# A change to a kernel

A Trainium2 kernel in raw Bass. Each change is traced through the code before it is run; then its result is given, and at the end why.

## The kernel

This version passes the check below. Parts that the changes do not touch are left out, as marked.

~~~python
from contextlib import ExitStack
import concourse.bass as bass
# ... lines 3 to 8 stand in the diff
AX = mybir.AxisListType
P = 128
UP = 2 * P
TAPS = 12
# ... lines 13 to 19 left out
def build(nc, x, bias, up_filter, dn_filter, ln1_w, ln1_b, pw1_w, pw1_b, dw_w, dw_b, sca_w, sca_b,
          pw2_w, pw2_b, ln2_w, ln2_b, pw3_w, pw3_b, pw4_w, pw4_b, beta1, beta2, out):
    B, C, H, W = x.shape
    assert (C, H, W) == (64, P, P) and tuple(up_filter.shape) == (TAPS, TAPS)
    IMGS = B * C
    STEPS = IMGS // 2
    HW = H * W
    HALF = HW // 2
    CHUNK_ROWS = 16
    CHUNKS = H // CHUNK_ROWS
    BLOCK_ROWS = 4
    BLOCKS = CHUNK_ROWS // BLOCK_ROWS
    N = BLOCK_ROWS * W
    TAIL = HALF // N
    l0_out = nc.dram_tensor("l0_out", [IMGS, H, W], F32, kind="Internal").ap()
    x_rows = x.rearrange("b c h w -> h (b c) w")
    l0_rows = l0_out.rearrange("n h w -> h n w")
    l0_half = l0_out.rearrange("n (s r) w -> s n (r w)", s=2)
    out_half = out.rearrange("b c (s r) w -> s (b c) (r w)", s=2)
    with ExitStack() as ctx:
        def sb(name, shape, dt=F32):
            return ctx.enter_context(nc.sbuf_tensor(name, shape, dt))
# ... lines 42 to 50 stand in the diff
        fits = sb("fits", [P, 4])
        is_rank1 = sb("is_rank1", [P, 1], I32)
# ... lines 53 to 55 left out
        gate = sb("gate", [P, HALF])
        split = sb("split", [P, 2, CHUNK_ROWS + 2, W + 2], F32R)
        paired = sb("paired", [P, 2, CHUNK_ROWS + 2, W + 2], F32R)
# ... lines 59 to 64 stand in the diff
                            for s in range(2))
        used = {}
        def work(home, pattern, **dims):
# ... lines 68 to 70 left out
            at = used.get(id(home), 0)
# ... lines 72 to 93 left out
        y2 = work(res_home, "p (s m w) -> p s m w", s=2, m=4, w=W)
        rawc = sb("rawc", [P, 2, CHUNK_ROWS + 2, W])
        masked2 = rawc[:, :, :, :].rearrange("p s r w -> p (s r w)")[:, 0:PAIRS * UP].rearrange(
# ... lines 97 to 122 stand in the diff
        wbd3_b = sb("wbd3_b", [P, 2, P])
        wbd4 = sb("wbd4", [P, P])
# ... lines 125 to 131 left out
        stats1 = sb("stats1", [P, TAIL, 6])
# ... lines 133 to 143 left out
        tap_index = sem("tap_index")
# ... lines 145 to 147 left out
        consts_ready = sem("consts_ready")
# ... lines 149 to 151 left out
        x_biased = sem("x_biased")
# ... lines 153 to 165 left out
        y_stored = [sem(f"y_stored{i}") for i in range(2)]
# ... lines 167 to 171 left out
        g_biased = sem("g_biased")
# ... lines 173 to 180 left out
        res_landed = [sem(f"res_landed{i}") for i in range(4)]
        stage_landed = [sem(f"stage_landed{i}") for i in range(2)]
# ... lines 183 to 188 stand in the diff
        split_done = sem("split_done")
        conv_done = sem("conv_done")
        tgate_ready = sem("tgate_ready")
        gate_done = sem("gate_done")
        bn1_done = sem("bn1_done")
        ln_chain = sem("ln_chain")
        stats_made = sem("stats_made")
        sp_waited = sem("sp_waited")
# ... lines 197 to 200 left out
        ln1_ready = sem("ln1_ready")
# ... lines 202 to 226 left out
        def each_step(eng, step, lags):
            def live(g):
                return [0 <= g - lag < STEPS for lag in range(lags)]
            for g in range(8):
                step(g, g // 2, g % 4, live(g))
            with eng.Fori(2, STEPS // 4) as i:
                for k in range(4):
                    step(i * 4 + k, i * 2 + k // 2, k, [True] * lags)
            for g in range(STEPS, STEPS + lags - 1):
                step(g, g // 2, g % 4, live(g))
        UNITS = IMGS // 4
# ... lines 238 to 245 left out
        def by_rank(eng, separable, general):
            eng.wait_ge(rank_known, 1)
            flag = eng.value_load(is_rank1[0:1, 0:1], min_val=0, max_val=1)
            with eng.If(flag > 0):
                separable()
            with eng.Else():
                general()
# ... lines 253 to 262 left out
        SLOTS = CHUNKS * BLOCKS
        PW2_AT = 1
        LN2_AT = PW2_AT + TAIL // 2
        FFN_AT = LN2_AT + 3
        BN1_AT = BLOCKS
# ... lines 268 to 273 stand in the diff
        def _(sp):
            for f, src in enumerate((up_filter, dn_filter)):
                sp.dma_start(filt[:, f, :, :].rearrange("p a b -> p (a b)"),
# ... lines 277 to 279 left out
            def load(u, slot, wait):
                if wait:
                    sp.wait_ge(x_biased, u - 1)
                sp.dma_start(raw[:, slot, :, :], x_rows[:, bass.ds(u * 4, 4), :]).then_inc(x_landed[slot], 16)
# ... lines 284 to 289 stand in the diff
                    load(u, u % 2, u >= 2)
                    if u >= AHEAD:
                        store(u - AHEAD, u % 2)
                with sp.Fori(3, UNITS // 2) as i:
# ... lines 294 to 299 stand in the diff
                    sp.wait_ge(y_stored[slot], 16 * (UNITS // 2))
            def general():
                def unit(u, slot, now, before):
                    if now:
                        if not (isinstance(u, int) and u < 2):
                            sp.wait_ge(g_biased, u - 1)
                        sp.dma_start(raw2[:, slot, :, :], x_rows[:, bass.ds(u * 4, 4), :]
                                     ).then_inc(g_landed[slot], 16)
                    if before:
                        sp.wait_ge(g_y_ready, u)
                        sp.dma_start(l0_rows[:, bass.ds(u * 4 - 4, 4), :], y2[:, 1 - slot, :, :]
                                     ).then_inc(g_stored[1 - slot], 16)
# ... lines 312 to 340 stand in the diff
                    sp.sem_inc(sp_waited, 1)
                for s in range(2):
                    sp.dma_start(res[64 * s:64 * s + 64, q * 4 * N:(q + 1) * 4 * N],
                                 l0_half[s, bass.ds(b * C, C), q * 4 * N:(q + 1) * 4 * N]
                                 ).then_inc(res_landed[q], 16)
            def store_out(b, q):
                slot = q % 2
                sp.wait_ge(outb_ready, b * TAIL + q * 2 + 2)
                sp.sem_inc(sp_waited, 1)
# ... lines 350 to 353 left out
            def batch(b, conv, tail, nxt):
                for c in range(CHUNKS):
# ... lines 356 to 362 left out
                    if c >= 4:
                        if tail:
                            store_out(b - 1, 2 * (c - 4))
# ... lines 366 to 377 stand in the diff
        @block.gpsimd
        def _(pool):
            for lo, n, base, step, per_row in ((0, UP, PAD_LO + 1, -1, 2), (UP, P, PAD_LO, -2, 1),
                                               (UP + P, P, P + PAD_LO, -2, 1)):
# ... lines 382 to 388 stand in the diff
            pool.memset(wbd4[:, :], 0.0).then_inc(tap_index, 1)
            pool.wait_ge(filt_landed, 48)
# ... lines 391 to 395 left out
            def separable():
                def unit(u, slot, now, before):
                    pool.wait_ge(x_landed[slot], (u - slot) * 8 + 16)
                    pool.tensor_tensor(biased[:, slot, :, :], raw[:, slot, :, :],
                                       bias_flat[:, bass.ds(u * 4, 4)].unsqueeze(2).to_broadcast([P, 4, W]),
                                       ALU.add).then_inc(x_biased, 1)
                    pool.wait_ge(x_hi_ready, u + 1)
                    pool.tensor_tensor(x_lo[:, slot, :, :], biased[:, slot, :, :], x_hi[:, slot, :, :],
                                       ALU.subtract).then_inc(x_split, 1)
                each_unit(pool, unit, False)
                pool.wait_ge(s4_done, STEPS)
            def general():
                pool.memset(x_pad[:, :, :, :], 0.0).then_inc(g_zeroed, 1)
                pool.memset(z_pad[:, :, :, :, :, :], 0.0).then_inc(g_zeroed, 1)
                pool.wait_ge(g_zeroed, 2)
                def unit(u, slot, now, before):
                    pool.wait_ge(g_landed[slot], (u - slot) * 8 + 16)
                    if not (isinstance(u, int) and u < 2):
                        pool.wait_ge(g_up_done, u * 4 - 4)
                    pool.tensor_tensor(x_pad[:, slot, :, 3:3 + W], raw2[:, slot, :, :],
                                       bias_flat[:, bass.ds(u * 4, 4)].unsqueeze(2).to_broadcast([P, 4, W]),
# ... lines 417 to 425 stand in the diff
                if c == 0:
                    lo = max(lo, 1)
                if c == CHUNKS - 1:
                    hi = min(hi, CHUNK_ROWS + 1)
                if piece == 0:
                    pool.wait_ge(split_hi, q + 1)
                pool.tensor_tensor(split[C:P, slot, lo:hi, 1:W + 1], rawc[C:P, slot, lo:hi, :],
                                   split[C:P, slot, lo:hi, 1:W + 1], ALU.subtract).then_inc(split_done, 1)
                pool.wait_ge(split_done, q * len(PIECES) + piece + 1)
            def tail_lo(source, hi_ready, n, slot, done):
                pool.wait_ge(hi_ready, n + 1)
# ... lines 437 to 442 stand in the diff
                for i in range(SLOTS):
                    if tail and i < TAIL // 2:
                        for j in (2 * i, 2 * i + 1):
                            tail_lo(gate[:, j * N:(j + 1) * N], gate_hi_ready, (b - 1) * TAIL + j, j % 4,
                                    gate_parts)
                    j = i - FFN_AT
# ... lines 449 to 458 stand in the diff
        @block.tensor
        def _(pe):
            def parts(t, a, lo, n):
                return t[:, a, lo:lo + n]
            def step(g, u, k, live):
# ... lines 464 to 487 left out
                if live[4]:
# ... lines 489 to 492 left out
                    acc = bank[3][:, :].rearrange("p (r m w) -> p r m w", r=2, m=2)
# ... lines 494 to 524 left out
            def separable():
                pe.wait_ge(bands_ready, 1)
                each_step(pe, step, 6)
            def general():
                pe.wait_ge(g_bands, 1)
                pe.wait_ge(g_zeroed, 2)
                def unit(u, slot, now, before):
                    if now:
                        pe.wait_ge(g_biased, u + 1)
                        for q in range(2):
                            for h in range(2):
                                acc = bank[2 * q + h]
# ... lines 537 to 539 left out
                                for t in taps:
                                    at = 3 + (t + q - 6) // 2
# ... lines 542 to 545 left out
                    if before:
# ... lines 547 to 550 left out
                        for t in range(PAIRS):
                            q = (t + 1) % 2
                            at = 3 + (t - 5 - q) // 2
                            for h in range(2):
                                mm = nc.tensor.matmul(bank[4][:, :], band2[:, t, UP + h * P:UP + (h + 1) * P],
                                                      z_pad[:, 1 - slot, q, h, :, at:at + W],
                                                      start=(n == 0), stop=(n == 2 * PAIRS - 1))
                                n += 1
# ... lines 559 to 566 stand in the diff
                if j == 0:
# ... lines 568 to 573 stand in the diff
                def window(tile, t):
                    lo = BLOCK_ROWS * j + t // 3
                    return tile[:, slot, lo:lo + BLOCK_ROWS, t % 3:t % 3 + W]
# ... lines 577 to 592 stand in the diff
                                          stop=(t == 8), skip_group_check=True)
                mm.then_inc(conv_done, 1)
            def swap_stats(n):
                pe.wait_ge(mv_ready, n + 1)
# ... lines 597 to 602 stand in the diff
                return nc.tensor.matmul(acc[:, :], w[:, 0, :], data[:, 1, :], start=False, stop=True)
            def pw2_block(b, j):
# ... lines 605 to 654 left out
        def _(act):
            def col_load(n, src, lo=0):
                for s in range(2):
                    act.dma_start(col[64 * s:64 * s + 64, n:n + 1], src[lo:lo + C, :]).then_inc(const_landed, 16)
# ... lines 659 to 673 left out
            for n, (src, rows) in enumerate(((pw1_w, P), (pw3_w, P), (pw2_w, C), (pw4_w, C), (sca_w, C))):
                for s in range(2):
                    act.dma_start(w_nat[0:rows, n, s, :], src[:, :]).then_inc(const_landed, 16)
            def step(g, u, k, live):
                if live[0] and k % 2 == 0:
                    act.wait_ge(x_biased, u + 1)
                    if not (isinstance(u, int) and u < 2):
                        act.wait_ge(s1_done, u * 2 - 2)
                    nc.scalar.activation(x_hi[:, k // 2, :, :], biased[:, k // 2, :, :],
                                         ACT.Copy).then_inc(x_hi_ready, 1)
                if live[2]:
# ... lines 685 to 688 left out
                    nc.scalar.activation(s1_hi[:, par, :, :].rearrange("p m u -> p (m u)"), bank[0][:, :],
                                         ACT.Copy).then_inc(s1_hi_ready, 1)
                if live[3]:
                    h, par = g - 3, (k - 3) % 2
                    for c in range(2):
# ... lines 694 to 696 left out
                        nc.scalar.activation(z[:, par, c, :, :].rearrange("p m u -> p (m u)"),
                                             bank[1 + c][:, :], ACT.Copy, scale=SLOPE).then_inc(z_scaled, 1)
                if live[4]:
# ... lines 700 to 703 left out
                    nc.scalar.activation(s3_hi[:, par, :, :].rearrange("p r n -> p (r n)"), bank[3][:, :],
                                         ACT.Copy).then_inc(s3_hi_ready, 1)
            def general():
                act.wait_ge(g_zeroed, 2)
                def unit(u, slot, now, before):
                    for n in range(4):
                        q, h = n // 2, n % 2
                        act.wait_ge(g_up_done, u * 4 + n + 1)
                        if n == 0 and not (isinstance(u, int) and u < 2):
                            act.wait_ge(g_down_done, u - 1)
                        nc.scalar.activation(z_pad[:, slot, q, h, :, 3:3 + W],
                                             bank[n][:, :].rearrange("p (m w) -> p m w", w=W),
                                             ACT.Copy, scale=SLOPE).then_inc(g_scaled, 1)
# ... lines 717 to 723 stand in the diff
                act.wait_ge(chunk_landed[slot], b * (16 * CHUNKS) + (c - slot) * 16 + 32)
                flat = rawc[:, slot, lo:hi, :].rearrange("p r w -> p (r w)")
                nc.scalar.activation(flat, flat, ACT.Identity, bias=ln1ab[:, 1:2],
                                     scale=ln1ab[:, 0:1]).then_inc(chunk_normed, 1)
            def pair_chunk(b, c):
                slot, q = c % 2, b * CHUNKS + c
                lo, hi = (1 if c == 0 else 0), CHUNK_ROWS + (1 if c == CHUNKS - 1 else 2)
                act.wait_ge(chunk_normed, q + 1)
                if not (isinstance(b, int) and b == 0 and c < 2):
# ... lines 733 to 738 stand in the diff
                if not (isinstance(b, int) and b == 0 and i < 2):
                    act.wait_ge(gate_done, n - 1)
                nc.scalar.activation(t_gate[:, i % 2, :], bank[i % 3][C:P, :], ACT.Identity,
                                     bias=col_o[C:P, 2:3]).then_inc(tgate_ready, 1)
# ... lines 743 to 745 left out
            def gate_hi(b, j):
                if j >= 4:
                    act.wait_ge(pw2_done, b * TAIL + j - 3)
                nc.scalar.activation(part[:, j % 4, 0, :], gate[:, j * N:(j + 1) * N],
                                     ACT.Copy).then_inc(gate_hi_ready, 1)
            def x2_hi(b, j):
# ... lines 752 to 754 left out
                nc.scalar.activation(part[:, j % 2, 0, :], res[:, j * N:(j + 1) * N],
                                     ACT.Copy).then_inc(x2_hi_ready, 1)
            def ffn_block(b, j):
# ... lines 758 to 769 left out
                if j < TAIL:
# ... lines 771 to 773 left out
                    nc.scalar.activation(part[:, 2 + j % 2, 0, :], gate2[:, j % 2, :],
                                         ACT.Copy).then_inc(gate2_hi_ready, 1)
# ... lines 776 to 782 stand in the diff
                        act.wait_ge(gate_done, b * SLOTS)
                    if tail and i < TAIL // 2:
                        for j in range(2):
# ... lines 786 to 793 stand in the diff
                    if conv:
                        gate_block(b, i)
# ... lines 796 to 800 left out
                        sqrt_var(ln2_index(b))
                    if tail and FFN_AT <= i < FFN_AT + TAIL + 2:
# ... lines 803 to 811 stand in the diff
            made = [0]
            def prep(ins):
                made[0] += 1
                ins.then_inc(dve_prep, 1)
                dve.wait_ge(dve_prep, made[0])
# ... lines 817 to 836 left out
            prep(nc.vector.scalar_tensor_tensor(
                out=resid[:, :, :, :].rearrange("p f a b -> p (f a b)"),
                in0=ratio[:, :, :, :].rearrange("p f a b -> p (f a b)"), scalar=RANK1_TOL,
                in1=resid[:, :, :, :].rearrange("p f a b -> p (f a b)"), op0=ALU.mult, op1=ALU.is_ge))
            prep(nc.vector.tensor_reduce(fits[:, 0:1], resid[:, :, :, :].rearrange("p f a b -> p (f a b)"),
# ... lines 842 to 848 stand in the diff
                        ins = nc.vector.tensor_scalar(masked[:, t, lo:hi], tap_of[:, lo:hi], float(t),
                                                      pairs[:, 2 * f + a, t:t + 1], ALU.is_equal, ALU.mult)
# ... lines 851 to 855 left out
            dve.sem_inc(bands_ready, 1)
# ... lines 857 to 861 left out
            for t in range(9):
                prep(nc.vector.tensor_scalar(masked[:, t, 0:P], w_nat[:, 0, :, :].rearrange("p a c -> p (a c)"),
                                             dwc[:, t:t + 1], None, ALU.mult))
                dve.sem_inc(taps_ready, 1)
# ... lines 866 to 868 left out
            for n, view in enumerate((dwc[:, 0:3], dwc[:, 6:9], dwc[:, 0:9:3], dwc[:, 2:9:3])):
                tap_sum(n, view)
# ... lines 871 to 876 stand in the diff
            dve.sem_inc(corr_ready, 1)
# ... lines 878 to 882 left out
            for dst, corners in ((edge_top, (4, 5)), (edge_bottom, (6, 7))):
                for at, n in zip((0, W - 1), corners):
                    prep(where(colsum[:, 0:1], n))
                    prep(nc.vector.tensor_tensor(dst[:, at:at + 1], dst[:, at:at + 1], colsum[:, 0:1], ALU.add))
# ... lines 887 to 902 stand in the diff
                    prep(nc.vector.tensor_copy(wbd3[lanes, o, own], bank[6][lanes, P + C * o:P + C * o + C]))
                prep(nc.vector.tensor_copy(wbd2[lanes, own], bank[6][lanes, 2 * P:2 * P + C]))
# ... lines 905 to 912 left out
            dve.sem_inc(consts_ready, 1)
            def step(g, u, k, live):
                if live[2]:
                    h, par = g - 2, k % 2
                    dve.wait_ge(s1_hi_ready, h + 1)
                    nc.vector.tensor_tensor(s1_lo[:, par, :, :].rearrange("p m u -> p (m u)"), bank[0][:, :],
                                            s1_hi[:, par, :, :].rearrange("p m u -> p (m u)"),
                                            ALU.subtract).then_inc(s1_out, 1)
                if live[3]:
                    h, par = g - 3, (k - 3) % 2
                    for c in range(2):
                        dve.wait_ge(z_scaled, h * 2 + 1 + c)
                        zc = z[:, par, c, :, :].rearrange("p m u -> p (m u)")
                        nc.vector.tensor_tensor(zc, zc, bank[1 + c][:, :], ALU.max).then_inc(z_ready, 1)
                if live[4]:
                    h, par = g - 4, k % 2
                    dve.wait_ge(s3_hi_ready, h + 1)
                    nc.vector.tensor_tensor(s3_lo[:, par, :, :].rearrange("p r n -> p (r n)"), bank[3][:, :],
                                            s3_hi[:, par, :, :].rearrange("p r n -> p (r n)"),
                                            ALU.subtract).then_inc(s3_out, 1)
                if live[5]:
                    h, kk = g - 5, (k - 5) % 4
                    slot, pos = kk // 2, 2 * (kk % 2)
                    dve.wait_ge(s4_done, h + 1)
                    if kk % 2 == 0 and not (isinstance(h, int) and h < 4):
                        dve.wait_ge(y_stored[slot], (h - kk) * 4)
                    nc.vector.tensor_copy(y[:, slot, pos:pos + 2, :].rearrange("p m w -> p (m w)"),
                                          bank[4][:, 0:2 * W]).then_inc(y_ready, 1)
            def general():
# ... lines 942 to 963 left out
                dve.sem_inc(g_bands, 1)
                def unit(u, slot, now, before):
# ... lines 966 to 972 left out
                    if before:
                        dve.wait_ge(g_down_done, u)
                        if not (isinstance(u, int) and u < 3):
                            dve.wait_ge(g_stored[1 - slot], (u + slot) * 8 - 16)
# ... lines 977 to 983 stand in the diff
                nc.vector.bn_aggr(mv[:, :], stats[:, :, :].rearrange("p a b -> p (a b)")).then_inc(mv_ready, 1)
            def norm_coefs(n, w, b_, ab, ready):
# ... lines 986 to 1003 left out
                dve.sem_inc(ready, 1)
# ... lines 1005 to 1011 stand in the diff
                slot, q = c % 2, b * CHUNKS + c
                lo, hi = (1 if c == 0 else 0), CHUNK_ROWS + (1 if c == CHUNKS - 1 else 2)
                if not (isinstance(b, int) and b == 0 and c < 2):
                    dve.wait_ge(conv_done, (q - 1) * BLOCKS)
                if c == 0:
                    nc.vector.memset(split[:, slot, 0, :].bitcast(F32), 0.0)
                    nc.vector.memset(paired[0:C, slot, 0, :].bitcast(F32), 0.0)
                if c == CHUNKS - 1:
# ... lines 1020 to 1025 stand in the diff
                                      rawc[C:P, slot, 1:hi, :]).then_inc(pair_bottom, 1)
            def gate_block(b, i, tail):
                n = b * SLOTS + i
                half, at = i // TAIL, i % TAIL
                dve.wait_ge(tgate_ready, n + 1)
                if tail and half == 0:
                    dve.wait_ge(gate_parts, (b - 1) * TAIL + at + 1)
                lanes = slice(64 * half, 64 * half + 64)
                nc.vector.scalar_tensor_tensor(
                    out=gate[lanes, at * N:(at + 1) * N], in0=bank[i % 3][0:C, :], scalar=col_o[0:C, 2:3],
                    in1=t_gate[:, i % 2, :], op0=ALU.add, op1=ALU.mult,
                    accum_out=gsum[lanes, at:at + 1]).then_inc(gate_done, 1)
            def pw2_pair(b, j0):
# ... lines 1039 to 1047 left out
                for j in (j0, j0 + 1):
                    dve.wait_ge(x2_ready, b * TAIL + j + 1)
                    nc.vector.bn_stats(stats2[:, j, :], res[:, j * N:(j + 1) * N]).then_inc(bn2_done, 1)
            def ffn_block(b, j):
# ... lines 1052 to 1062 left out
                if j < TAIL:
                    dve.wait_ge(tgate2_ready, n + 1)
                    dve.wait_ge(u1_done, n + 1)
                    if not (isinstance(b, int) and b == 0 and j < 2):
                        dve.wait_ge(gate2_parts, n - 1)
# ... lines 1068 to 1079 stand in the diff
                    if conv and i % BLOCKS == 0 and i < SLOTS - BLOCKS:
                        split_chunk(b, i // BLOCKS + 1)
                    if nxt and i == SPLIT_AT:
                        split_chunk(b + 1, 0)
                    if tail and i == 0:
# ... lines 1085 to 1090 left out
                        nc.vector.tensor_tensor(w2_part[:, 1, :], wbd2_b[:, :], w2_part[:, 0, :],
                                                ALU.subtract).then_inc(w2_ready, 1)
# ... lines 1093 to 1103 left out
                    if tail and i == LN2_AT + 2:
# ... lines 1105 to 1112 left out
                        nc.vector.tensor_tensor(w3_part[:, 1, :, :], wbd3_b[:, :, :], w3_part[:, 0, :, :],
                                                ALU.subtract).then_inc(w3_ready, 1)
                    if tail and FFN_AT <= i < FFN_AT + TAIL + 2:
                        ffn_block(b - 1, i - FFN_AT)
                    if nxt and i == LN1_AT:
                        dve.wait_ge(bn1_done, (b + 2) * TAIL)
# ... lines 1119 to 1121 left out
                if conv:
                    dve.wait_ge(gate_done, (b + 1) * SLOTS)
# ... lines 1124 to 1129 left out
def kernel(**inputs):
# ... lines 1131 to 1139 left out
    shape = inputs["x"].shape
# ... lines 1141 to 1144 left out
~~~

## The check

Each version is built for the chip and then run in the instruction-level simulator with its race detector on. The run must end, and the outputs must be finite and agree with the reference within bounds. A version can fail by a data race, a semaphore race, a deadlock, NaN or inf, wrong values, a read of memory that it has not written, or a refusal by the build. The simulator fills memory that was never written with NaN and refuses most reads of bytes that still belong to an earlier tile.

## Change 1, to the kernel above

~~~diff
--- before.py
+++ after.py
@@ -3,6 +3,7 @@
 from concourse import mybir
 F32 = mybir.dt.float32
 F32R = mybir.dt.float32r
+BF16 = mybir.dt.bfloat16
 I32 = mybir.dt.int32
 ALU = mybir.AluOpType
 ACT = mybir.ActivationFunctionType
@@ -42,9 +43,19 @@
         def sem(name):
             return ctx.enter_context(nc.semaphore(name))
         bank = [ctx.enter_context(nc.psum_tensor(f"bank{i}", [P, 512], F32)) for i in range(8)]
-        filt = sb("filt", [P, 2, TAPS, TAPS])
-        ratio = sb("ratio", [P, 2, TAPS, TAPS])
-        resid = sb("resid", [P, 2, TAPS, TAPS])
+        stage = sb("stage", [P, 2, 2 * N])
+        stage_home = stage[:, :, :].rearrange("p s n -> p (s n)")
+        taken = [0]
+        def prep_only(pattern, **dims):
+            n = 1
+            for d in dims.values():
+                n *= d
+            taken[0] += n
+            assert taken[0] <= stage_home.shape[-1]
+            return stage_home[:, taken[0] - n:taken[0]].rearrange(pattern, **dims)
+        filt = prep_only("p (f a b) -> p f a b", f=2, a=TAPS, b=TAPS)
+        ratio = prep_only("p (f a b) -> p f a b", f=2, a=TAPS, b=TAPS)
+        resid = prep_only("p (f a b) -> p f a b", f=2, a=TAPS, b=TAPS)
         recip = sb("recip", [P, 2])
         factor = sb("factor", [P, 4, TAPS + 2])
         pairs = sb("pairs", [P, 4, PAIRS])
@@ -59,6 +70,7 @@
         masked = gate[:, 0:PAIRS * BAND].rearrange("p (t o) -> p t o", t=PAIRS)
         t_out = sb("t_out", [P, 2, 2, N])
         part = sb("part", [P, 4, 2, N], F32R)
+        col_pair = sb("col_pair", [P, 2, CHUNK_ROWS, W], F32R)
         band = t_out[:, :, :, :].rearrange("p a b n -> p (a b n)")[:, 0:2 * BAND].rearrange(
             "p (a o) -> p a o", a=2)
         band_hi, band_lo = (part[:, s, :, :].rearrange("p h n -> p (h n)").rearrange("p (a o) -> p a o", a=2)
@@ -97,26 +109,26 @@
             "p (t o) -> p t o", t=PAIRS)
         bias_bc = rawc[:, :, :, :].rearrange("p s r w -> p (s r w)")[:, PAIRS * UP:PAIRS * UP + IMGS].rearrange(
             "p (b c) -> p b c", b=B)
-        stage = sb("stage", [P, 2, 2 * N])
         w_hi = sb("w_hi", [P, 9, P], F32R)
         w_lo_pair = sb("w_lo_pair", [P, 3, P], F32R)
-        w_lo_last = sb("w_lo_last", [P, 3, P], F32R)
+        w_lo_col = sb("w_lo_col", [P, P], F32R)
+        w_lo_last = sb("w_lo_last", [P, P], F32R)
         t_gate = sb("t_gate", [C, 2, N])
         t_gate2 = sb("t_gate2", [P, 2, N])
         gate2 = sb("gate2", [P, 2, N])
-        ident = sb("ident", [P, P])
+        ident = prep_only("p (a b) -> p (a b)", a=1, b=P)
         swap = sb("swap", [P, P])
         diag_of = sb("diag_of", [P, P], I32)
         part_of = sb("part_of", [P, P], I32)
-        w_nat = sb("w_nat", [P, 5, 2, C])
-        w_tap = sb("w_tap", [P, 2, C])
+        w_nat = prep_only("p (n a c) -> p n a c", n=5, a=2, c=C)
         dwc = sb("dwc", [P, 9])
         colsum = sb("colsum", [P, 8])
-        corr_o = sb("corr_o", [P, P])
+        corr_o = prep_only("p (a b) -> p (a b)", a=1, b=P)
         corr = sb("corr", [P, P])
-        edge_cols = sb("edge_cols", [P, BLOCK_ROWS, 2])
-        edge_top = sb("edge_top", [P, W])
-        edge_bottom = sb("edge_bottom", [P, W])
+        corr_part = sb("corr_part", [P, P], BF16)
+        edge_cols = sb("edge_cols", [P, BLOCK_ROWS, 2], BF16)
+        edge_top = sb("edge_top", [P, W], BF16)
+        edge_bottom = sb("edge_bottom", [P, W], BF16)
         wbd2 = sb("wbd2", [P, P])
         wbd2_b = sb("wbd2_b", [P, P])
         wbd3 = sb("wbd3", [P, 2, P])
@@ -183,6 +195,9 @@
         pads_zeroed = sem("pads_zeroed")
         pair_top = sem("pair_top")
         pair_bottom = sem("pair_bottom")
+        col_lower = sem("col_lower")
+        col_upper = sem("col_upper")
+        first_landed = sem("first_landed")
         chunk_landed = [sem(f"chunk_landed{i}") for i in range(2)]
         chunk_normed = sem("chunk_normed")
         split_hi = sem("split_hi")
@@ -268,6 +283,7 @@
         LN1_AT = SLOTS - 8
         SPLIT_AT = SLOTS - BLOCKS
         PIECES = ((0, 6), (6, 12), (12, CHUNK_ROWS + 2))
+        PIECE_AT = ((0,), (1,), (2,), ())
         def ln2_index(b):
             return 2 * b if not (isinstance(b, int) and b == B) else 2 * B - 1
         @block.sync
@@ -284,6 +300,30 @@
             def store(u, slot):
                 sp.wait_ge(y_ready, u * 2 + 2)
                 sp.dma_start(l0_rows[:, bass.ds(u * 4, 4), :], y[:, slot, :, :]).then_inc(y_stored[slot], 16)
+            def load_chunk(b, c, slot, wait=True):
+                q = b * CHUNKS + c
+                if wait:
+                    sp.wait_ge(split_done, (q - 1) * len(PIECES))
+                    sp.wait_ge(pair_top, q - 1)
+                    sp.wait_ge(pair_bottom, q - 1)
+                    sp.wait_ge(col_lower, q - 1)
+                    sp.wait_ge(col_upper, q - 1)
+                    sp.sem_inc(sp_waited, 1)
+                lo = 1 if c == 0 else 0
+                n = CHUNK_ROWS + 2 - lo - (1 if c == CHUNKS - 1 else 0)
+                row = 0 if c == 0 else c * CHUNK_ROWS - 1
+                for s in range(2):
+                    sp.dma_start(rawc[64 * s:64 * s + 64, slot, lo:lo + n, :],
+                                 l0_out[bass.ds(b * C, C), row:row + n, :]).then_inc(chunk_landed[slot], 16)
+            def load_first(biased_count, early):
+                if early:
+                    for slot in range(2):
+                        sp.wait_ge(y_stored[slot], 16 * (C // 8))
+                for s in range(2):
+                    sp.dma_start(gate[64 * s:64 * s + 64, :], l0_half[s, 0:C, :]).then_inc(first_landed, 16)
+                load_chunk(0, 0, 0, False)
+                sp.wait_ge(biased_count, UNITS)
+                load_chunk(0, 1, 1, False)
             def separable():
                 AHEAD = 4
                 for u in range(AHEAD + 2):
@@ -294,6 +334,7 @@
                     for k in range(2):
                         load(i * 2 + k, k, True)
                         store(i * 2 + k - AHEAD, k)
+                load_first(x_biased, True)
                 for u in range(UNITS - AHEAD, UNITS):
                     store(u, u % 2)
                 for slot in range(2):
@@ -312,29 +353,16 @@
                 each_unit(sp, unit, True)
                 for slot in range(2):
                     sp.wait_ge(g_stored[slot], 16 * (UNITS // 2))
+                load_first(g_biased, False)
             by_rank(sp, separable, general)
             def load_stage(b, q):
                 slot = q % 2
-                if not (isinstance(b, int) and b == 0 and q < 2):
-                    sp.wait_ge(bn1_done, b * TAIL + q * 2 - 2)
-                    sp.sem_inc(sp_waited, 1)
+                sp.wait_ge(bn1_done, b * TAIL + q * 2 - 2)
+                sp.sem_inc(sp_waited, 1)
                 for s in range(2):
                     sp.dma_start(stage[64 * s:64 * s + 64, slot, :],
                                  l0_half[s, bass.ds(b * C, C), q * 2 * N:(q + 1) * 2 * N]
                                  ).then_inc(stage_landed[slot], 16)
-            def load_chunk(b, c, slot, wait=True):
-                q = b * CHUNKS + c
-                if wait:
-                    sp.wait_ge(split_done, (q - 1) * len(PIECES))
-                    sp.wait_ge(pair_top, q - 1)
-                    sp.wait_ge(pair_bottom, q - 1)
-                    sp.sem_inc(sp_waited, 1)
-                lo = 1 if c == 0 else 0
-                n = CHUNK_ROWS + 2 - lo - (1 if c == CHUNKS - 1 else 0)
-                row = 0 if c == 0 else c * CHUNK_ROWS - 1
-                for s in range(2):
-                    sp.dma_start(rawc[64 * s:64 * s + 64, slot, lo:lo + n, :],
-                                 l0_out[bass.ds(b * C, C), row:row + n, :]).then_inc(chunk_landed[slot], 16)
             def load_res(b, q):
                 if not (isinstance(b, int) and b == 0):
                     sp.wait_ge(sum_ready, b * TAIL - TAIL + q * 4 + 4)
@@ -366,12 +394,6 @@
                             store_out(b - 1, 2 * (c - 4) + 1)
                         if conv:
                             load_res(b, c - 4)
-            load_stage(0, 0)
-            load_stage(0, 1)
-            load_chunk(0, 0, 0, False)
-            load_chunk(0, 1, 1, False)
-            for q in range(2, TAIL // 2):
-                load_stage(0, q)
             each_batch(sp, batch)
             for slot in range(2):
                 sp.wait_ge(out_stored[slot], 32 * B * (TAIL // 4))
@@ -382,7 +404,11 @@
                 pool.iota(tap_of[:, lo:lo + n], [[step, n]], base=base,
                           channel_multiplier=per_row).then_inc(tap_index, 1)
             pool.iota(diag_of[:, :], [[-1, P]], base=0, channel_multiplier=1).then_inc(tap_index, 1)
-            pool.iota(part_of[:, :], [[0, P]], base=0, channel_multiplier=1).then_inc(tap_index, 1)
+            for n, at in enumerate(range(0, P, 32)):
+                pool.wait_ge(tap_index, 4 + n)
+                pool.iota(part_of[at:at + 32, :], [[0, P]], base=0, channel_multiplier=1).then_inc(tap_index, 1)
+            pool.wait_ge(tap_index, 8)
+            pool.memset(col_pair[:, :, :, 0:1].bitcast(F32), 0.0).then_inc(tap_index, 1)
             pool.memset(corr_o[:, :], 0.0).then_inc(tap_index, 1)
             pool.memset(wbd2[:, :], 0.0).then_inc(tap_index, 1)
             pool.memset(wbd3[:, :, :], 0.0).then_inc(tap_index, 1)
@@ -417,9 +443,11 @@
                                        ALU.add).then_inc(g_biased, 1)
                 each_unit(pool, unit, False)
             by_rank(pool, separable, general)
-            pool.memset(split[:, :, :, :].bitcast(F32), 0.0).then_inc(pads_zeroed, 1)
-            pool.memset(paired[:, :, :, :].bitcast(F32), 0.0).then_inc(pads_zeroed, 1)
+            pool.memset(split[:, :, :, 0:W + 2:W + 1].bitcast(F32), 0.0).then_inc(pads_zeroed, 1)
+            pool.memset(paired[:, :, :, 0:W + 2:W + 1].bitcast(F32), 0.0).then_inc(pads_zeroed, 1)
             pool.wait_ge(pads_zeroed, 2)
+            pool.memset(paired[C:P, :, CHUNK_ROWS + 1, :].bitcast(F32), 0.0).then_inc(pads_zeroed, 1)
+            pool.wait_ge(pads_zeroed, 3)
             def split_lo(b, c, piece):
                 slot, q = c % 2, b * CHUNKS + c
                 lo, hi = PIECES[piece]
@@ -437,6 +465,16 @@
                 pool.tensor_tensor(part[:, slot, 1, :], source, part[:, slot, 0, :],
                                    ALU.subtract).then_inc(done, 1)
                 pool.wait_ge(done, n + 1)
+            def col_upper_half(b, c):
+                slot, q = c % 2, b * CHUNKS + c
+                rows = CHUNK_ROWS - (1 if c == CHUNKS - 1 else 0)
+                if not (isinstance(b, int) and b == 0 and c < 2):
+                    pool.wait_ge(conv_done, (q - 1) * BLOCKS)
+                pool.wait_ge(chunk_normed, q + 1)
+                pool.tensor_copy(col_pair[C:P, slot, 0:rows, :],
+                                 rawc[C:P, slot, 2:2 + rows, :]).then_inc(col_upper, 1)
+                pool.wait_ge(col_upper, q + 1)
+            col_upper_half(0, 0)
             for piece in range(len(PIECES)):
                 split_lo(0, 0, piece)
             def batch(b, conv, tail, nxt):
@@ -449,10 +487,12 @@
                     if tail and 0 <= j + 1 < TAIL:
                         tail_lo(res[:, (j + 1) * N:(j + 2) * N], x2_hi_ready, (b - 1) * TAIL + j + 1,
                                 (j + 1) % 2, x2_parts)
-                    if conv and i % BLOCKS < len(PIECES) and i < SLOTS - BLOCKS:
-                        split_lo(b, i // BLOCKS + 1, i % BLOCKS)
-                    if nxt and 0 <= i - SPLIT_AT < len(PIECES):
-                        split_lo(b + 1, 0, i - SPLIT_AT)
+                    following = (b, i // BLOCKS + 1) if i < SPLIT_AT else (b + 1, 0)
+                    if conv and i < SPLIT_AT or nxt and i >= SPLIT_AT:
+                        if i % BLOCKS == 0:
+                            col_upper_half(*following)
+                        for piece in PIECE_AT[i % BLOCKS]:
+                            split_lo(*following, piece)
                     if tail and 0 <= j < TAIL:
                         tail_lo(gate2[:, j % 2, :], gate2_hi_ready, (b - 1) * TAIL + j, 2 + j % 2, gate2_parts)
             each_batch(pool, batch)
@@ -559,8 +599,6 @@
                         mm.then_inc(g_down_done, 1)
                 each_unit(pe, unit, True)
             by_rank(pe, separable, general)
-            pe.wait_ge(consts_ready, 1)
-            pe.wait_ge(pads_zeroed, 2)
             def conv_block(b, i):
                 c, j = i // BLOCKS, i % BLOCKS
                 slot, q, n = c % 2, b * CHUNKS + c, b * SLOTS + i
@@ -568,6 +606,8 @@
                     pe.wait_ge(split_done, (q + 1) * len(PIECES))
                     pe.wait_ge(pair_top, q + 1)
                     pe.wait_ge(pair_bottom, q + 1)
+                    pe.wait_ge(col_lower, q + 1)
+                    pe.wait_ge(col_upper, q + 1)
                 if not (isinstance(b, int) and b == 0 and i < 3):
                     pe.wait_ge(gate_done, n - (1, 1, 4)[i] if i < 3 else n - 2)
                 acc = bank[i % 3]
@@ -577,16 +617,18 @@
                 for t in range(3):
                     nc.tensor.matmul(acc[:, :], w_lo_pair[:, t, :], window(paired, t), start=(t == 0),
                                      stop=False, skip_group_check=True)
-                    nc.tensor.matmul(acc[:, :], w_lo_last[:, t, :], window(paired, 6 + t), start=False,
-                                     stop=False, skip_group_check=True)
+                nc.tensor.matmul(acc[:, :], w_lo_col[:, :], col_pair[:, slot, BLOCK_ROWS * j:BLOCK_ROWS * (j + 1), :],
+                                 start=False, stop=False, skip_group_check=True)
+                nc.tensor.matmul(acc[:, :], w_lo_last[:, :], window(paired, 8), start=False,
+                                 stop=False, skip_group_check=True)
                 nc.tensor.matmul(acc[:, :].rearrange("p (r w) -> p r w", w=W)[:, :, 0:W:W - 1],
-                                 corr[:, :], edge_cols[:, :, :], start=False, stop=False,
+                                 corr_part[:, :], edge_cols[:, :, :], start=False, stop=False,
                                  skip_group_check=True)
                 if i == 0:
-                    nc.tensor.matmul(acc[:, 0:W], corr[:, :], edge_top[:, :], start=False,
+                    nc.tensor.matmul(acc[:, 0:W], corr_part[:, :], edge_top[:, :], start=False,
                                      stop=False, skip_group_check=True)
                 if i == SLOTS - 1:
-                    nc.tensor.matmul(acc[:, N - W:N], corr[:, :], edge_bottom[:, :],
+                    nc.tensor.matmul(acc[:, N - W:N], corr_part[:, :], edge_bottom[:, :],
                                      start=False, stop=False, skip_group_check=True)
                 for t in range(9):
                     mm = nc.tensor.matmul(acc[:, :], w_hi[:, t, :], window(split, t), start=False,
@@ -597,6 +639,8 @@
                 nc.tensor.matmul(bank[7][:, 0:2], swap[:, :], mv[:, :], start=True,
                                  stop=True).then_inc(mv_swapped, 1)
             swap_stats(0)
+            pe.wait_ge(consts_ready, 1)
+            pe.wait_ge(pads_zeroed, 3)
             def three_terms(acc, w, data):
                 nc.tensor.matmul(acc[:, :], w[:, 1, :], data[:, 0, :], start=True, stop=False)
                 nc.tensor.matmul(acc[:, :], w[:, 0, :], data[:, 0, :], start=False, stop=False)
@@ -717,7 +761,6 @@
                 each_unit(act, unit, False)
             by_rank(act, lambda: each_step(act, step, 6), general)
             act.wait_ge(consts_ready, 1)
-            act.wait_ge(pads_zeroed, 2)
             def norm_chunk(b, c):
                 slot = c % 2
                 lo, hi = (1 if c == 0 else 0), CHUNK_ROWS + (1 if c == CHUNKS - 1 else 2)
@@ -733,6 +776,9 @@
                     act.wait_ge(conv_done, (q - 1) * BLOCKS)
                 nc.scalar.activation(paired[0:C, slot, lo:hi, 1:W + 1], rawc[0:C, slot, lo:hi, :],
                                      ACT.Copy).then_inc(pair_top, 1)
+                rows = CHUNK_ROWS - (1 if c == CHUNKS - 1 else 0)
+                nc.scalar.activation(col_pair[0:C, slot, 0:rows, 1:W], rawc[0:C, slot, 2:2 + rows, 0:W - 1],
+                                     ACT.Copy).then_inc(col_lower, 1)
             def gate_block(b, i):
                 n = b * SLOTS + i
                 act.wait_ge(conv_done, n + 1)
@@ -776,7 +822,9 @@
             sqrt_var(0)
             act.wait_ge(ln1_ready, 1)
             norm_chunk(0, 0)
+            act.wait_ge(pads_zeroed, 3)
             pair_chunk(0, 0)
+            norm_chunk(0, 1)
             def batch(b, conv, tail, nxt):
                 for i in range(SLOTS):
                     if tail and i == 0:
@@ -786,8 +834,7 @@
                             gate_hi(b - 1, 2 * i + j)
                     if tail and 0 <= i - FFN_AT + 1 < TAIL:
                         x2_hi(b - 1, i - FFN_AT + 1)
-                    if conv and i % BLOCKS == 0 and i < SLOTS - BLOCKS:
-                        norm_chunk(b, i // BLOCKS + 1)
+                    if conv and i % BLOCKS == 0 and i < SPLIT_AT:
                         pair_chunk(b, i // BLOCKS + 1)
                     if nxt and i == SPLIT_AT:
                         pair_chunk(b + 1, 0)
@@ -803,9 +850,14 @@
                         ffn_block(b - 1, i - FFN_AT)
                     if nxt and i == LN1_AT + 1:
                         sqrt_var(b * 2 + 1)
-                    if nxt and i == LN1_AT + 2:
-                        act.wait_ge(ln1_ready, b + 2)
-                        norm_chunk(b + 1, 0)
+                    if i % BLOCKS == BLOCKS - 1:
+                        c = i // BLOCKS + 2
+                        if conv and c < CHUNKS:
+                            norm_chunk(b, c)
+                        if nxt and c >= CHUNKS:
+                            if c == CHUNKS:
+                                act.wait_ge(ln1_ready, b + 2)
+                            norm_chunk(b + 1, c - CHUNKS)
             each_batch(act, batch)
         @block.vector
         def _(dve):
@@ -842,7 +894,7 @@
                                          AX.X, ALU.min))
             prep(nc.vector.tensor_copy(is_rank1[:, :], fits[:, 0:1]))
             dve.sem_inc(rank_known, 1)
-            dve.wait_ge(tap_index, 9)
+            dve.wait_ge(tap_index, 13)
             for a in range(2):
                 for lo, hi, f in ((0, UP, 0), (UP, BAND, 1)):
                     for t in range(PAIRS):
@@ -871,6 +923,8 @@
                 prep(nc.vector.tensor_scalar(corr_o[:, n:n + 1], corr_o[:, n:n + 1], -1.0, None, ALU.mult))
             for n, t in enumerate((0, 2, 6, 8)):
                 tap_sum(4 + n, dwc[:, t:t + 1])
+            for at in (32, 64):
+                prep(nc.vector.tensor_copy(corr_o[:, at:at + 8], corr_o[:, 0:8]))
             prep(nc.vector.tensor_reduce(colsum[:, 0:1], dwc[:, :], AX.X, ALU.add))
             prep(nc.vector.scalar_tensor_tensor(out=col_o[:, 2:3], in0=colsum[:, 0:1], scalar=col_o[:, 1:2],
                                                 in1=col_o[:, 0:1], op0=ALU.mult, op1=ALU.add))
@@ -887,16 +941,22 @@
             for r in range(BLOCK_ROWS):
                 for s in range(2):
                     prep(where(edge_cols[:, r, s:s + 1], 2 + s))
-            prep(nc.vector.memset(w_lo_last[:, :, :].bitcast(F32), 0.0))
+            prep(nc.vector.memset(w_lo_last[:, :].bitcast(F32), 0.0))
             for t in range(9):
                 dve.wait_ge(pe_prep, t + 1)
                 prep(nc.vector.tensor_copy(w_hi[:, t, :], bank[5][:, 0:P]))
-                lanes = slice(C, P) if t // 3 == 1 else slice(0, C)
-                low = w_lo_last if t // 3 == 2 else w_lo_pair
-                nc.vector.tensor_tensor(low[lanes, t % 3, :], bank[5][lanes, 0:P], w_hi[lanes, t, :],
+                lanes = slice(C, P) if t in (3, 4, 5, 7) else slice(0, C)
+                low = w_lo_pair[lanes, t % 3, :] if t < 6 else w_lo_col[lanes, :] if t < 8 else w_lo_last[lanes, :]
+                nc.vector.tensor_tensor(low, bank[5][lanes, 0:P], w_hi[lanes, t, :],
                                         ALU.subtract).then_inc(w1_ready, 1)
             dve.wait_ge(pe_prep, 10)
             prep(nc.vector.tensor_copy(corr[:, :], bank[6][:, 0:P]))
+            prep(nc.vector.tensor_copy(corr_part[:, :], corr[:, :]))
+            for first in (32, 64):
+                for at in range(first, 96, 32):
+                    lanes = slice(at, at + 32)
+                    prep(nc.vector.tensor_tensor(corr[lanes, :], corr[lanes, :], corr_part[lanes, :], ALU.subtract))
+                    prep(nc.vector.tensor_copy(corr_part[lanes, :], corr[lanes, :]))
             for s in range(2):
                 lanes, own = slice(64 * s, 64 * s + 64), slice(64 * s, 64 * s + 64)
                 for o in range(2):
@@ -977,7 +1037,22 @@
                         nc.vector.tensor_copy(y2[:, 1 - slot, :, :].rearrange("p m w -> p (m w)"),
                                               bank[4][:, :]).then_inc(g_y_ready, 1)
                 each_unit(dve, unit, True)
-            by_rank(dve, lambda: each_step(dve, step, 6), general)
+            def bn_first(j):
+                if j == 0:
+                    dve.wait_ge(first_landed, 32)
+                nc.vector.bn_stats(stats1[:, j, :], gate[:, j * N:(j + 1) * N]).then_inc(bn1_done, 1)
+            def separable():
+                def step_and_stats(g, u, k, live):
+                    step(g, u, k, live)
+                    if isinstance(g, int) and g >= STEPS:
+                        for j in range(4 * (g - STEPS), min(4 * (g - STEPS) + 4, TAIL)):
+                            bn_first(j)
+                each_step(dve, step_and_stats, 6)
+            def general_and_stats():
+                general()
+                for j in range(TAIL):
+                    bn_first(j)
+            by_rank(dve, separable, general_and_stats)
             CHAIN = 9
             def halves_stats(n, stats):
                 dve.sem_inc(stats_made, 1)
@@ -1005,7 +1080,7 @@
             def bn1(b, j):
                 slot = j // 2 % 2
                 if j % 2 == 0:
-                    dve.wait_ge(stage_landed[slot], b * (8 * TAIL) + (j // 4 + 1) * 32)
+                    dve.wait_ge(stage_landed[slot], (b - 1) * (8 * TAIL) + (j // 4 + 1) * 32)
                 nc.vector.bn_stats(stats1[:, j, :], stage[:, slot, j % 2 * N:(j % 2 + 1) * N]
                                    ).then_inc(bn1_done, 1)
             def split_chunk(b, c):
@@ -1020,6 +1095,7 @@
                     nc.vector.memset(split[:, slot, CHUNK_ROWS + 1, :].bitcast(F32), 0.0)
                     nc.vector.memset(paired[0:C, slot, CHUNK_ROWS + 1, :].bitcast(F32), 0.0)
                     nc.vector.memset(paired[C:P, slot, CHUNK_ROWS, :].bitcast(F32), 0.0)
+                    nc.vector.memset(col_pair[:, slot, CHUNK_ROWS - 1, :].bitcast(F32), 0.0)
                 dve.wait_ge(chunk_normed, q + 1)
                 nc.vector.tensor_copy(split[:, slot, lo:hi, 1:W + 1], rawc[:, slot, lo:hi, :]).then_inc(split_hi, 1)
                 nc.vector.tensor_copy(paired[C:P, slot, 0:hi - 1, 1:W + 1],
@@ -1068,12 +1144,10 @@
                     nc.vector.scalar_tensor_tensor(out=gate2[:, j % 2, :], in0=bank[6][:, :],
                                                    scalar=bias3[:, 0:1], in1=t_gate2[:, j % 2, :],
                                                    op0=ALU.add, op1=ALU.mult).then_inc(gate2_ready, 1)
-            for j in range(TAIL):
-                bn1(0, j)
             dve.wait_ge(bn1_done, TAIL)
             halves_stats(0, stats1)
             norm_coefs(0, LN1W, LN1B, ln1ab, ln1_ready)
-            dve.wait_ge(pads_zeroed, 2)
+            dve.wait_ge(pads_zeroed, 3)
             split_chunk(0, 0)
             def batch(b, conv, tail, nxt):
                 for i in range(SLOTS):
~~~

### Trace

**Step 1. Inventory, in the diff's order.**
- BF16 added. `filt`, `ratio`, `resid`, `ident`, `w_nat`, `corr_o` become views of `stage`. `w_tap` is removed.
- New `col_pair`, `w_lo_col`, `corr_part`; `w_lo_last` shrinks; the edge tiles become bf16.
- New semaphores `col_lower`, `col_upper`, `first_landed`; new `PIECE_AT`.
- SP: `load_chunk` gains two waits. `load_first` loads `gate` and chunks 0 and 1. The batch-0 stage loads go.
- Pool: `part_of` comes from four iotas; `col_pair` column 0 is zeroed; pad memsets are narrower; `col_upper_half` is added.
- PE: taps 6 and 7 share one matmul; bf16 edge matmuls; constant and pad waits move after `swap_stats(0)`.
- ACT: writes the lower half of `col_pair`; `norm_chunk` runs earlier.
- DVE: three-part bf16 split of `corr`; `bn_first` from `gate`; `bn1` count rebased.

**Step 2. Stage views.** N = 512, so `stage_home` holds 2048 elements. The takings are 3·288 = 864, then 992, 1632 and 1760. The assert holds and the views are disjoint. The first stage DMA is `load_stage(1, 0)`, which waits `bn1_done` ≥ 16 − 2 = 14. Those increments come from `bn_first`, behind all DVE preparation, which itself waits on `pe_prep`. General filter use also precedes `g_bands`. No printed line reads `w_tap`; left-out lines cannot be checked for it.

**Step 3. Stage counts.** From b = 1, each slot receives four q values of 32, or 128 = 8·TAIL per batch. `(b - 1) * (8 * TAIL)` starts at 0, so the first wait is 32. This matches the removed batch-0 loads.

**Step 4. Can `load_first` read `l0_out` too early?** Images 0 to 63 are 16 units, 8 per slot, so 128 per semaphore, which is `16 * (C // 8)`. Two DMAs sharing a semaphore could fill a count early, as the Trainium skill's DMA page warns. Here DVE waits `y_stored[slot], (h - kk) * 4` before refilling a slot: for unit 16, h = 32 and the value is 128. Store 9 of a slot therefore follows full completion of the first 8. The remaining stores touch other images.

**Step 5. Does SP block itself there?** Stores up to unit UNITS − 5 are issued beforehand. For B = 2 that is 28 units, 14 per slot. B = 1 would stop at 6 per slot; the shape is left out, and the batch loop implies more. `x_biased` ≥ UNITS needs all loads, already issued, and `x_hi` of unit UNITS − 2. The pipeline at that point writes y near unit UNITS − 5, needing store UNITS − 7. No cycle.

**Step 6. DVE in the drain steps.** g runs STEPS to STEPS + 4 and j covers 0–3, 4–7, 8–11, 12–15, then an empty range: 16 increments. At g = STEPS it waits `first_landed` 32, both DMAs in full. SP issues the gate DMAs before its `x_biased` wait, so they do not depend on later DVE work.

**Step 7. What do these DMAs overwrite?** `masked` is in `gate`, and its readers finish during preparation. `bias_bc` starts at PAIRS·UP in `rawc`. In the general path `at` for t = 0..11 spans 0..6, pointing to PAIRS of 12 or so, hence offset about 3072. A slot is 18·128 = 2304 elements, so the bias sits in slot 1. Chunk 0 goes to slot 0 at once, and chunk 1 waits for `biased_count`. The general path first waits for every `g_stored`. Whether another work buffer sits in `gate` is in left-out lines.

**Step 8. Pads no longer wholly zeroed.** `0:W+2:W+1` gives columns 0 and 129. `split` rows 0–17 are all written; row 0 of chunk 0 and row 17 of chunk 7 have memsets. Upper `paired` receives rows 0–16, and row 17 is zeroed by the third memset, after a wait at 2. Chunk 7 writes rows 0–15 and DVE zeroes row 16. PE, ACT and DVE wait for 3 before touching them. No NaN can reach the zero weights.

**Step 9. Tap algebra.** Tap 6 at (r, w) is padded column w, raw column w − 1, row r + 2: the ACT copy supplies it in the lower lanes, with column 0 zero. Tap 7 is raw column w, row r + 2: Pool's copy in the upper lanes. Weights: t = 6 goes to lanes 0–63, t = 7 to 64–127 of `w_lo_col`. Tap 8 uses the lower lanes of `w_lo_last`, whose upper lanes are zero. Tap 7's own-lane residue is subtracted from `bank[5][lanes]`. All nine are covered once.

**Step 10. `col_pair` hazards.** Chunk 7 has rows = 15 and DVE zeroes row 15, disjoint from the ACT and Pool writes; PE sees it behind `pair_bottom`. Writers of q wait `conv_done` ≥ (q − 1)·4, which frees chunk q − 2. PE waits both counts at q + 1. A reload of `rawc` for q waits both at q − 1. At i = 28, Pool's q = 8b + 8 wants 32b + 28 blocks, exactly those before i.

**Step 11. Earlier normalization.** i = 3 gives chunk 2, i = 23 gives 7, i = 27 gives (b+1, 0) and i = 31 gives (b+1, 1); with the two prelude chunks, every chunk occurs once in order. Could DVE overwrite `ln1ab` too soon? Its new coefficients need `sqrt_var` at i = 25, after chunk 7's use at 23. At 31, loading (b+1, 1) needs chunk 7's copies from i = 24 to 26. SP's preceding output waits concern ffn work before then. SP's exact load order is partly left out.

**Step 12. Pool counts.** The iotas reach 3, 4, then 8; `col_pair` makes 9 and four more memsets 13, the new DVE wait. Pool consumes piece 0, 1, 2 at i mod 4 = 0, 1, 2.

**Step 13. Bf16 correction.** Columns 0–7 of `corr_o` repeat at 32 and 64. After transposition rows 0, 32 and 64 hold copies; the loop leaves the high, middle and low parts. `part_of` restarts per 32 partitions if iota counts from its start partition; the Trainium skill does not say. Group 96 then meets zero rows. Both matmul operands are bf16, and edge values are 0 or 1. Each vector subtraction has both inputs starting in one quadrant.

**Step 14. PE's moved waits.** `swap_stats(0)` waits `mv_ready`, issued by DVE after its constants, so `swap` is ready. Conv blocks still follow both moved waits.

**Step 15. Space.** Removed: 3456 + 512 + 2560 + 512 + 512 + 1024 + 528 = 9104 bytes per partition. Added: 16384 + 512 + 256 = 17152. Growth is 8048 bytes; the full total cannot be formed, since several allocations are left out.

**Step 16. Weighing.** No fault follows from the printed lines. Residual risks are the space total, iota's partition origin and hidden aliases of `gate`. The riskiest new access is the early gate load during the upsampling pipeline; `sp.wait_ge(y_stored[slot], 16 * (C // 8))` orders its source. A pass is expected.

Verdict before the run: it passes the check (chance of passing: 79 in 100).

### Result

The version passed the check.

## Why change 1 passed

A near version failed with a data race:

~~~text
RaceCondition: Serialization hazard (Pool instruction with Q7 core 2 writing SBUF partitions 32-47 then Pool instruction with Q7 core 0 writing SBUF partitions 32-47): the earlier instruction is Pool instruction #9 and engine Pool is only synchronized with Pool instructions through #4 when the current instruction issues; two Q7 cores both reading, or both writing, the same 16 SBUF partitions at the same time can corrupt data and hang the Pool engine (seen on trn2 hardware). Make the Pool engine wait for the earlier instruction's completion before it issues the current one.
Earlier instruction:
[cut]
~~~

From that version to this one:

~~~diff
--- before.py
+++ after.py
@@ -405,6 +405,8 @@
                           channel_multiplier=per_row).then_inc(tap_index, 1)
             pool.iota(diag_of[:, :], [[-1, P]], base=0, channel_multiplier=1).then_inc(tap_index, 1)
-            for at in range(0, P, 32):
+            for n, at in enumerate(range(0, P, 32)):
+                pool.wait_ge(tap_index, 4 + n)
                 pool.iota(part_of[at:at + 32, :], [[0, P]], base=0, channel_multiplier=1).then_inc(tap_index, 1)
+            pool.wait_ge(tap_index, 8)
             pool.memset(col_pair[:, :, :, 0:1].bitcast(F32), 0.0).then_inc(tap_index, 1)
             pool.memset(corr_o[:, :], 0.0).then_inc(tap_index, 1)
~~~

The replaced full-width iota of `part_of` became four iotas starting at partitions 0, 32, 64 and 96. The deciding rule, a settled fact that the message illustrates, is that in a Pool compute instruction the Q7 cores are counted from the operand's start partition. So in `part_of[32:64]` core 0 writes partitions 32-47, while in a full-width instruction core 2 owns them. The GPSIMD page adds that consecutive Pool instructions are no barrier between cores.

The near version had no wait inside the loop. Its message reports core 2, then core 0, both writing partitions 32-47. The pair is likely the full-width `diag_of` iota, then the `part_of` iota starting at 32; the message cuts off the names. Different buffers do not help, because the hazard concerns the partitions.

Here `pool.wait_ge(tap_index, 4 + n)` waits for 4, 5, 6 and 7, so each iota follows completion of all before it. `pool.wait_ge(tap_index, 8)` covers the way back to the full-width `col_pair` memset. Before the change every instruction of this opening run started at partition 0, so each core kept its own partitions and needed no such wait.

The later moves to start 64 and back are covered too: `pads_zeroed` 2 and 3 surround the upper `paired` memset, and `tail_lo` and `split_lo` end by waiting on `done` and `split_done`.

On a chip. No chip run of this version is shown, and a pass in the simulator leaves that open.

The trace in hindsight. The forecast was right. It did not rest on the riskiest place: step 12 counted 4, 8, 9 and 13 correctly but did not mention the Pool waits between the iotas, and step 13 asked only about iota values. Neither asked which core writes which partitions. Step 8 noted the wait at 2 without its core meaning. Step 7 guessed "12 or so" for PAIRS and left hidden aliases of `gate` open; step 13 took the edge values from an unprinted helper; steps 5, 11 and 15 rested partly on left-out lines. The pass settles, for the simulator and the tested inputs, that space sufficed, that the restarted iota gives usable values, and that no hidden alias raced.

To carry over. When a full-width Pool instruction is split into ones that start at other partitions, map each Q7 core from each start partition and check for a completion wait at every change of start, the return to full width included, even where the buffers differ.
